# A change to a kernel

A Trainium2 kernel in raw Bass. Each change is traced through the code before it is run; then its result is given, and at the end why.

## The inputs

From the reference program:

~~~python
kernel_name = 'mk_perceiver_d1_seqx_r4_7c4dc3'
~~~

The reference program's inputs, by name, type and shape:

~~~text
x: float32 [1, 128, 256]
ctx_1024: float32 [1, 12544, 256]
L0_xattn_Wq: float32 [256, 256]
L0_xattn_bq: float32 [256]
L0_xattn_Wk: float32 [256, 256]
L0_xattn_bk: float32 [256]
L0_xattn_Wv: float32 [256, 256]
L0_xattn_bv: float32 [256]
L0_attn_w_ln1: float32 [256]
L0_attn_w_ln2: float32 [256]
L0_attn_W_qkvz: float32 [256, 3072]
L0_attn_W_ba: float32 [256, 16]
L0_attn_conv_w: float32 [2048, 4]
L0_attn_dt_bias: float32 [8]
L0_attn_A_log: float32 [8]
L0_attn_gate_norm_w: float32 [128]
L0_attn_W_out: float32 [1024, 256]
L0_attn_W_router: float32 [256, 8]
L0_attn_W_gate_e: float32 [8, 256, 128]
L0_attn_W_up_e: float32 [8, 256, 128]
L0_attn_W_down_e: float32 [8, 128, 256]
L0_ffn_rw1: float32 [256, 1024]
L0_ffn_rb1: float32 [1024]
L0_ffn_rw2: float32 [1024, 8]
L0_ffn_rb2: float32 [8]
L0_ffn_W1: float32 [8, 256, 1024]
L0_ffn_b1: float32 [8, 1024]
L0_ffn_W2: float32 [8, 1024, 256]
L0_ffn_b2: float32 [8, 256]
~~~

## The kernel

This version passes the check below. Parts that the changes do not touch are left out, as marked.

~~~python
from contextlib import ExitStack
import concourse.bass as bass
from concourse import mybir
P = 128
T = 128
D = 256
DC = D // P
S = 12544
GT = 7
NG = S // P // GT
RING = 4
GK = GT * P
HALF = GK // 2
NC = DC * GT
HK, HV = 4, 8
KEY, VAL = HK * P, HV * P
CONV = 2 * KEY + VAL
NCH = CONV // P
E = 8
FF = 1024
# ... lines 21 to 26 stand in the diff
F32 = mybir.dt.float32
F32R = mybir.dt.float32r
# ... lines 29 to 32 left out
def columns(sizes):
    at, out = 0, {}
# ... lines 35 to 45 left out
EARLY_CUTS = (0, EARLY["wq"][0], EARLY["wv"][0], EARLY_N)
# ... lines 47 to 55 left out
def perceiver(nc, early, late, experts, ctx, bv, b2, out):
    with ExitStack() as stack:
# ... lines 58 to 76 left out
        gateT = R2[0:E, 2048:2048 + P]
        b2_sb = sb("b2_sb", D, rows=E)
        psum = stack.enter_context(nc.psum_tensor("psum", [P, 8, 512], F32))
        bank = [psum[:, i, :] for i in range(8)]
# ... lines 81 to 93 left out
        ones = early_at("ones")
        conv_w = early_at("conv_w").rearrange("p (c j) -> p c j", j=4)
# ... lines 96 to 98 left out
        w_qkvz = late_at("qkvz", c=DC)
        w_ba = late_at("ba", c=DC)
        w_out = late_at("out", c=HV)
        w_gate = late_at("gate", c=DC)
        w_up = late_at("up", c=DC)
        w_down = late_at("down", c=E)
# ... lines 105 to 116 left out
        gstrict = R1[:, 3072:4096].rearrange("p (h t) -> p h t", h=HV)
        X = R1[:, 4096:5120].rearrange("p (h t) -> p h t", h=HV)
        Y = R1[:, 5120:6144].rearrange("p (h t) -> p h t", h=HV)
        Bv = R1[:, 6144:7168].rearrange("p (h t) -> p h t", h=HV)
        qkvT = R2[:, 0:2048].rearrange("p (c t) -> p c t", c=NCH)
        squares = R2[:, 2048:3072].rearrange("p (c t) -> p c t", c=2 * HK)
        zs = R2[:, 3072:4096].rearrange("p (h t) -> p h t", h=HV)
# ... lines 124 to 129 stand in the diff
        prodT = R1[:, 3072:4096].rearrange("p (e i) -> p e i", e=E)
        relT = R2[:, 0:1024].rearrange("p (c t) -> p c t", c=FC)
        hT = [R2[:, 4096 + 1024 * i:5120 + 1024 * i].rearrange("p (c t) -> p c t", c=FC) for i in range(2)]
        xn = sb("xn", D)
        xT = sb("xT", D)
# ... lines 135 to 137 left out
        hh = sb("hh", D)
        O = sb("O", D)
        xb = sb("xb", D)
        x1 = sb("x1", D)
        h0, xh = x, xb
        smalls, SMALL_N = columns([
            ("stats", 6), ("mv", 2), ("sd", 2), ("rs", 2), ("qb", 1), ("M", 2), ("mx", 1), ("nb", 1), ("dm", 2),
# ... lines 145 to 151 stand in the diff
            lo, hi = smalls[name]
# ... lines 153 to 166 stand in the diff
        s = {n: sem(n) for n in names}
        ctx_in = [sem(f"ctx_in{r}") for r in range(RING)]
# ... lines 169 to 171 left out
        def _(sp):
            def early_part(i, done):
                at = slice(EARLY_CUTS[i], EARLY_CUTS[i + 1])
                sp.dma_start(E_sb[:, at], early[:, at]).then_inc(s[done], 16)
            early_part(0, "early_in")
            early_part(1, "early2_in")
            sp.dma_start(bv_sb[:, :], bv).then_inc(s["rows_in"], 16)
            sp.dma_start(b2_sb[:, :], b2).then_inc(s["rows_in"], 16)
            ctx_g = ctx.rearrange("(p g t) d -> p g (t d)", p=P, g=NG)
            R1g = R1[:, :].rearrange("p (r n) -> p r n", r=RING)
            def group(g, r):
                sp.dma_start(R1g[:, r, :], ctx_g[:, g, :]).then_inc(ctx_in[r], 16)
# ... lines 184 to 208 left out
        def _(pool):
            nc.gpsimd.memset(s_("eps", 0, 1), LN_EPS).then_inc(s["eps_set"], 1)
            nc.gpsimd.memset(s_("eps", 1, 2), LN_EPS * RMS_EPS).then_inc(s["eps_set"], 1)
            nc.gpsimd.memset(s_("eps", 2, 3), RMS_EPS).then_inc(s["eps_set"], 1)
            nc.gpsimd.memset(s_("eps", 3, 4), 1.0).then_inc(s["eps_set"], 1)
# ... lines 214 to 217 left out
            def ctx_lo_parts(g, r):
                pool.wait_ge(s["ctx_hi"], g + 1)
                nc.gpsimd.tensor_tensor(ctxNv[1][:, r % 2], ring[:, r], ctxNv[0][:, r % 2], ALU.subtract).then_inc(s["ctx_lo"], 1)
# ... lines 221 to 225 left out
            pool.wait_ge(s["pv_done"], NG)
            pool.wait_ge(s["early_in"], 16)
# ... lines 228 to 233 stand in the diff
        @block.tensor
        def _(pe):
            def transposes(pairs, done):
                for o, i in pairs:
                    last = nc.tensor.transpose(o, i, ident)
                last.then_inc(done, 1)
            def wide(o, lhs, rhs, n=DC):
                for c in range(n):
                    last = nc.tensor.matmul(o, lhs(c), rhs(c), start=(c == 0), stop=(c == n - 1))
                return last
            def half(t, c):
                return t[:, c * P:(c + 1) * P]
            def ctx_transposes(g, r, quads):
                for q in quads:
                    if q == 3:
                        pe.wait_ge(s["ctxT_lo"], g * 4 + 1)
                    blocks = range(4 * q, min(4 * q + 4, NC))
                    transposes([(bank[CTX_BANKS[q]][:, (b % 4) * P:(b % 4 + 1) * P],
                                 ring[:, r, b % GT, (b // GT) * P:(b // GT + 1) * P]) for b in blocks],
                               s["ctx_transposed"])
# ... lines 254 to 257 left out
            pe.wait_ge(s["early2_in"], 16)
            pe.wait_ge(s["consts_set"], 4)
            nc.tensor.matmul(bank[3][:, 0:D], sixteenth[:, :], bv_sb[:, :], start=True, stop=True).then_inc(s["bv_ready"], 1)
            pe.wait_ge(s["ln_xT"], 1)
            for m in range(DC):
# ... lines 263 to 269 stand in the diff
            a = EARLY["bk"][0]
            wide(bank[6][:, D:D + 1], lambda c: half(QT, c), lambda c: E_sb[:, a + c:a + c + 1]).then_inc(s["g_ready"], 1)
            def scores(g, first=False):
                if not first:
# ... lines 274 to 288 left out
            def attend(g, r, first=False):
# ... lines 290 to 293 left out
                for i, (t, a, b) in enumerate(terms):
                    if i == 0:
                        pe.wait_ge(s["probsT_lo"], g * 2 + 1)
                    if i == 4 * 3:
                        pe.wait_ge(s["probsT_lo"], g * 2 + 2)
# ... lines 299 to 305 stand in the diff
            ctx_transposes(1, 1, range(4))
            probs_transposes(0, first=True)
# ... lines 308 to 322 left out
            transposes([(half(bank[0], c), half(O, c)) for c in range(DC)], s["o_T"])
            pe.wait_ge(s["o_copied"], 1)
            wide(bank[1][:, 0:D], lambda c: half(OT, c), lambda c: wv[:, c, :]).then_inc(s["att_ready"], 1)
            pe.wait_ge(s["late_in"], 16 * LATE_PARTS)
            pe.wait_ge(s["xz_done"], 1)
# ... lines 328 to 369 stand in the diff
                    if lv == 1:
                        pe.wait_ge(s["x_init"], b + 1)
                    else:
                        pe.wait_ge(s["xy_done"], 2 * (lv - 2) + b + 1)
# ... lines 374 to 378 left out
                    last.then_inc(s["t_mm"], 1)
                for b in range(2):
                    pe.wait_ge(s["t_done"], 2 * (lv - 1) + b + 1)
                    st = steps[lv % 2]
                    for k in range(4):
                        h = 4 * b + k
                        if lv < LEVELS - 1:
                            nc.tensor.matmul(bank[1 + b][:, k * 64:(k + 1) * 64].rearrange("p (n w) -> p n w", w=bs),
                                             Y[:, h, :], st[:, h, :].rearrange("p (n z w) -> p n z w", z=2, w=bs)[:, :, 0, :],
                                             start=True, stop=True)
                        last = nc.tensor.matmul(bank[1 + b][:, 256 + k * 64:256 + (k + 1) * 64].rearrange("p (n w) -> p n w", w=bs),
# ... lines 390 to 395 stand in the diff
                for k in range(4):
                    last = nc.tensor.matmul(bank[3 + b][:, k * P:(k + 1) * P], Y[:, 4 * b + k, :], Bv[:, 4 * b + k, :], start=True, stop=True)
                last.then_inc(s["delta_mm"], 1)
            for b in range(2):
                pe.wait_ge(s["delta_done"], b + 1)
                for k in range(4):
# ... lines 402 to 428 stand in the diff
            pe.wait_ge(s["xf_copied"], 1)
            for b in range(2):
                for k in range(4):
                    n = 4 * b + k
                    last = wide(bank[3 + b][:, k * P:(k + 1) * P], lambda c: rw1[:, c, n * P:(n + 1) * P], lambda c: half(xT, c))
# ... lines 434 to 438 left out
            last.then_inc(s["sc_mm"], 1)
# ... lines 440 to 457 left out
            pe.wait_ge(s["gate_done"], 1)
            nc.tensor.transpose(bank[7][0:E, 0:P], s_("gate"), ident).then_inc(s["gate_T"], 1)
            pe.wait_ge(s["gateT_done"], 1)
            nc.tensor.matmul(bank[0][:, 0:D], gateT[:, :], b2_sb[:, :], start=True, stop=True).then_inc(s["b2_mm"], 1)
        @block.scalar
        def _(act):
            chain = [0]
            def link(ins):
                chain[0] += 1
# ... lines 467 to 472 stand in the diff
            nc.scalar.activation(s_("negA"), early_at("A_log"), ACT.Exp).then_inc(s["exp_tab"], 1)
            act.wait_ge(s["q_ready"], 1)
            a = EARLY["bq"][0]
            for m in range(DC):
                nc.scalar.activation(QT[:, m * P:(m + 1) * P], bank[5][:, m * P:(m + 1) * P], ACT.Identity,
                                     bias=E_sb[:, a + m:a + m + 1]).then_inc(s["q_done"], 1)
            def hi_parts(g, quads, first=False):
                if not first:
                    act.wait_ge(s["scores_ready"], g)
                for q in quads:
                    act.wait_ge(s["ctx_transposed"], g * 4 + (q + 1))
                    n = min(512, NC * P - 512 * q)
                    nc.scalar.activation(ctxT[0][:, 512 * q:512 * q + n], bank[CTX_BANKS[q]][:, 0:n], ACT.Copy).then_inc(s["ctxT_hi"], 1)
            def exps(g, b, first=False):
# ... lines 487 to 490 left out
                nc.scalar.activation(probs[:, :].rearrange("p (z k) -> p z k", z=2), psum[:, 2:4, 0:HALF], ACT.Exp,
                                     bias=s_("nb"), accum_out=s_("rowsum", b, b + 1)).then_inc(s["exp_done"], 1)
# ... lines 493 to 521 left out
            act.wait_ge(s["o_T"], 1)
            nc.scalar.activation(OT[:, :], bank[0][:, 0:D], ACT.Copy).then_inc(s["o_copied"], 1)
# ... lines 524 to 576 stand in the diff
                                     scale=early_at("gate_norm")).then_inc(s["coreT_done"], 1)
            act.wait_ge(s["h_done"], 1)
            link(nc.scalar.activation(scratch[:, :], hh[:, :], ACT.Square, accum_out=s_("sd", 0, 1)))
            nc.scalar.activation(s_("sd", 1, 2), s_("sd", 0, 1), ACT.Sqrt, scale=1.0 / D, bias=s_("eps", 2, 3)).then_inc(s["hsd_done"], 1)
# ... lines 581 to 588 stand in the diff
            act.wait_ge(s["x3_done"], 1)
            nc.scalar.activation(s_("sd", 0, 1), s_("mv", 1, 2), ACT.Sqrt, bias=s_("eps", 0, 1)).then_inc(s["ln3_sd"], 1)
            act.wait_ge(s["sc_in"], 1)
            nc.scalar.activation(s_("th"), s_("dm", 0, 1), ACT.Tanh, scale=0.5).then_inc(s["sc_th"], 1)
            a = EARLY["b1"][0]
            with act.Fori(0, E // SLOTS) as i:
                for j in range(SLOTS):
                    act.wait_ge(s["h_mm"], i * 8 + (2 * j + 1))
                    act.wait_ge(s["y_mm"], i * SLOTS + (j + 1))
                    for k in range(4):
# ... lines 599 to 604 stand in the diff
            chain = [0]
            def link(ins):
                chain[0] += 1
                ins.then_inc(s["dve_chain"], 1)
                dve.wait_ge(s["dve_chain"], chain[0])
# ... lines 610 to 612 left out
            def lo_parts(g, quads):
                for q in quads:
                    dve.wait_ge(s["ctxT_hi"], g * 4 + (q + 1))
                    n = min(512, NC * P - 512 * q)
                    at = slice(512 * q, 512 * q + n)
                    V.tensor_tensor(ctxT[1][:, at], bank[CTX_BANKS[q]][:, 0:n], ctxT[0][:, at], ALU.subtract).then_inc(s["ctxT_lo"], 1)
            V.memset(s_("dummy", 0, 1), 0.0).then_inc(s["y_free"], 2)
            V.memset(s_("dummy", 1, 2), 0.0).then_inc(s["y_mm"], 2)
            V.memset(s_("dummy", 2, 3), 0.0).then_inc(s["acc_done"], 1)
            for j in range(EARLY_SLOTS):
                V.memset(s_("dummy", 3 + j, 4 + j), 0.0).then_inc(slot_in[j], 1)
# ... lines 624 to 627 left out
            V.tensor_scalar(xn[:, :], x, s_("mv", 0, 1), s_("rs", 0, 1), ALU.subtract, ALU.mult).then_inc(s["ln_xn"], 1)
            V.tensor_scalar(s_("w1p"), early_at("w_ln1"), 1.0, None, ALU.add).then_inc(s["dve_chain"], 1)
            V.tensor_scalar(s_("w2p"), early_at("w_ln2"), 1.0, None, ALU.add).then_inc(s["dve_chain"], 1)
            chain[0] += 2
            dve.wait_ge(s["ln_T"], 1)
# ... lines 633 to 639 stand in the diff
            V.tensor_tensor(G[1][:, :], bank[6][:, 0:D], G[0][:, :], ALU.subtract).then_inc(s["g_done"], 1)
            dve.wait_ge(s["g_done"], 3)
            dve.wait_ge(s["consts_set"], 4)
            def maxima(g, b):
                dve.wait_ge(s["scores_ready"], g + 1)
                V.tensor_reduce(s_("mx"), psum[:, 2:4, 0:HALF], mybir.AxisListType.XY, ALU.max).then_inc(s["mx_done"], 1)
                dve.wait_ge(s["mx_done"], g * 2 + 1)
                V.tensor_scalar(s_("M", 1 - b, 2 - b), s_("mx"), s_("qb"), s_("M", b, b + 1), ALU.add, ALU.max).then_inc(s["mx_done"], 1)
                dve.wait_ge(s["mx_done"], g * 2 + 2)
                V.tensor_tensor(s_("dm", b, b + 1), s_("M", b, b + 1), s_("M", 1 - b, 2 - b), ALU.subtract).then_inc(s["dm_done"], 1)
                V.tensor_tensor(s_("nb"), s_("qb"), s_("M", 1 - b, 2 - b), ALU.subtract).then_inc(s["max_ready"], 1)
            def accumulate(g, b):
                dve.wait_ge(s["pv_done"], g + 1)
                dve.wait_ge(s["acc_done"], g + 1)
                V.scalar_tensor_tensor(O[:, :], O[:, :], s_("al", b, b + 1), bank[6][:, 0:D], ALU.mult, ALU.add).then_inc(s["acc_done"], 1)
            def sums(g, b):
                dve.wait_ge(s["exp_done"], g + 1)
                dve.wait_ge(s["alpha_done"], g + 1)
                dve.wait_ge(s["l_done"], g)
                V.scalar_tensor_tensor(s_("l"), s_("l"), s_("al", b, b + 1), s_("rowsum", b, b + 1), ALU.mult, ALU.add).then_inc(s["l_done"], 1)
            def probs_lo_parts(g):
                for q, tiles in ((0, 4), (1, 3)):
# ... lines 662 to 668 stand in the diff
            lo_parts(1, [3])
            probs_lo_parts(0)
# ... lines 671 to 690 left out
            moments(x1[:, :]).then_inc(s["var1_done"], 1)
            dve.wait_ge(s["sd1_done"], 2)
            link(V.reciprocal(s_("rs"), s_("sd")))
            V.tensor_scalar(xn[:, :], x1[:, :], s_("mv", 0, 1), s_("rs", 1, 2), ALU.subtract, ALU.mult).then_inc(s["xz_done"], 1)
            V.tensor_scalar(h0[:, :], x1[:, :], s_("mv", 0, 1), s_("rs", 0, 1), ALU.subtract, ALU.mult).then_inc(s["h0_done"], 1)
            dve.wait_ge(s["xz_T"], 1)
            for c in range(DC):
                last = V.tensor_scalar(xT[:, c * P:(c + 1) * P], bank[0][:, c * P:(c + 1) * P], s_("w1p", c, c + 1), None, ALU.mult)
                if c == 0:
                    link(last)
            last.then_inc(s["xz_copied"], 1)
            dve.wait_ge(s["ba_done"], 1)
# ... lines 703 to 724 stand in the diff
            for h in range(HV):
                last = V.tensor_scalar(gstrict[:, h, :], strict, s_("g", h, h + 1), None, ALU.mult)
                if h < HV - 1:
# ... lines 728 to 745 stand in the diff
                dve.wait_ge(s["gram_done"], b + 1)
                for k in range(4):
# ... lines 748 to 754 left out
                odd = AW[:, 4 * b:4 * b + 4, 0, :].rearrange("p h (n z) -> p h n z", z=2)[:, :, :, 1]
                tmp = delta[:, 4 * b:4 * b + 4, 0:64]
# ... lines 757 to 762 stand in the diff
                bs = 2 ** lv
                st = steps[lv % 2]
                def first(t, b, z):
# ... lines 766 to 768 left out
                for b in range(2):
                    dve.wait_ge(s["t_mm"], 2 * (lv - 1) + b + 1)
                    dve.wait_ge(s["steps_zeroed"], max(2, lv))
                    m = masks[:, lv - 1:lv, :].to_broadcast([P, 4, 64]).rearrange("p h (n w) -> p h n w", w=bs)
                    V.tensor_tensor(first(st, b, 0), four(bank[0 if b == 0 else 7][:, 0:256]), m, ALU.mult).then_inc(s["t_done"], 1)
                for b in range(2):
                    dve.wait_ge(s["xy_mm"], 2 * (lv - 1) + b + 1)
                    if lv < LEVELS - 1:
# ... lines 777 to 813 stand in the diff
                dve.wait_ge(s[tanh_done], 1)
                link(V.tensor_scalar(s_("w", 0, 1), s_("th"), 0.5, 0.5, ALU.mult, ALU.add))
                link(V.tensor_scalar(s_("w", 1, 2), s_("th"), -0.5, 0.5, ALU.mult, ALU.add))
                link(V.tensor_scalar(s_("e1"), s_("e1"), s_("w", 0, 1), None, ALU.mult))
# ... lines 818 to 824 stand in the diff
                for k in range(4):
                    e = 4 * b + k
                    V.scalar_tensor_tensor(prod[:, e, :], gact[:, e, :], s_("route", e, e + 1), bank[5 + b][:, k * P:(k + 1) * P], ALU.mult, ALU.mult)\
# ... lines 828 to 833 left out
            V.tensor_scalar(xn[:, :], O[:, :], s_("mv", 0, 1), s_("rs", 0, 1), ALU.subtract, ALU.mult).then_inc(s["xf_done"], 1)
            dve.wait_ge(s["xf_T"], 1)
            V.tensor_copy(xT[:, :], bank[1][:, 0:D]).then_inc(s["xf_copied"], 1)
            a = EARLY["rb1"][0]
            for b in range(2):
                dve.wait_ge(s["r1_mm"], b + 1)
                for k in range(4):
                    n = 4 * b + k
                    V.tensor_scalar(relT[:, n, :], bank[3 + b][:, k * P:(k + 1) * P], E_sb[:, a + n:a + n + 1], 0.0, ALU.add, ALU.max)\
# ... lines 843 to 849 stand in the diff
            with dve.Fori(0, E // SLOTS) as i:
                for j in range(SLOTS):
                    dve.wait_ge(s["h_mm"], i * 8 + (2 * j + 2))
                    dve.wait_ge(s["y_mm"], i * SLOTS + (j + 1))
                    for k in range(4):
                        last = V.tensor_scalar(hT[j % 2][:, 4 + k, :], bank[4 + 2 * (j % 2)][:, k * P:(k + 1) * P],
                                               E_sb[:, bass.ds(i * (SLOTS * FC) + (a + j * FC + 4 + k), 1)], 0.0, ALU.add, ALU.max)
                    last.then_inc(s["hT2_done"], 1)
                    dve.wait_ge(s["y_mm"], i * SLOTS + (j + 3))
# ... lines 859 to 866 stand in the diff
    k, n = w.shape
# ... lines 868 to 878 left out
    for lv in range(1, LEVELS):
# ... lines 880 to 927 left out
~~~

## The check

Each version is built for the chip and then run in the instruction-level simulator with its race detector on. The run must end, and the outputs must be finite and agree with the reference within bounds. A version can fail by a data race, a semaphore race, a deadlock, NaN or inf, wrong values, a read of memory that it has not written, or a refusal by the build. The simulator fills memory that was never written with NaN and refuses most reads of bytes that still belong to an earlier tile.

## Change 1, to the kernel above

~~~diff
--- before.py
+++ after.py
@@ -21,6 +21,8 @@
 FC = FF // P
 SLOTS = 4
 LEVELS = 7
+CHANNELS = (1, 0, 2, 3)
+V_LEVEL = 3
 CTX_BANKS = (0, 1, 7, 0)
 LN_EPS, RMS_EPS = 1e-5, 1e-6
 NORM = 1.0 / 16.0
@@ -124,6 +126,8 @@
         steps = [R2[:, 4096 + 1024 * i:5120 + 1024 * i].rearrange("p (h t) -> p h t", h=HV) for i in range(2)]
         delta = R2[:, 6144:7168].rearrange("p (h t) -> p h t", h=HV)
         core = R2[:, 7168:8192].rearrange("p (h t) -> p h t", h=HV)
+        rawv = core
+        tap = gstrict
         coreT = R1[:, 2048:3072].rearrange("p (h t) -> p h t", h=HV)
         gact = R1[:, 0:1024].rearrange("p (e i) -> p e i", e=E)
         prod = R1[:, 1024:2048].rearrange("p (e i) -> p e i", e=E)
@@ -145,7 +149,7 @@
             ("al", 2), ("rowsum", 2), ("l", 1), ("rl", 1), ("w1p", DC), ("w2p", DC), ("negA", HV), ("beta", HV),
             ("u", HV), ("au", HV), ("sp", HV), ("g", HV), ("ba", 2 * HV), ("n2", 2 * HK), ("kap", HV), ("ki", HK), ("kn", HK), ("eq", HK),
             ("ms", HV), ("f", HV), ("lg", E), ("top", 8), ("w", 2), ("th", 1), ("idf", 8), ("e1", E), ("e2", E),
-            ("route", E), ("gate", E), ("eps", 4), ("dummy", 8)])
+            ("route", E), ("gate", E), ("eps", 4), ("dummy", 8), ("spare", 2)])
         sm = sb("smalls", SMALL_N)
         topi = sb("topi", 8, U32)
         def s_(name, a=0, b=None):
@@ -153,14 +157,14 @@
             return sm[:, lo + a:(hi if b is None else lo + b)]
         names = """early_in early3_in rows_in late_in out_done
             consts_set eps_set
-            early2_in dve_chain act_chain steps_zeroed y_free credit mx_done dm_done l_done exp_tab m_done y_ident cleared
+            early2_in dve_chain act_chain pool_chain conv_v steps_zeroed y_free credit mx_done dm_done l_done exp_tab m_done y_ident cleared
             ln_var ln_sd ln_xn ln_T ln_xT q_ready q_done g_ready g_done qb_done bv_ready
             ctx_transposed ctxT_hi ctxT_lo ctx_hi ctx_lo probsT_hi scores_ready max_ready exp_done alpha_done probs_transposed probsT_lo pv_done acc_done
             o_T o_copied att_ready
             var1_done sd1_done xz_done xz_T xz_copied ba_done ba_read softplus_in u_ready eau_done ln1p_done g_done2 gs_done
             proj_bank tap0_done conv_done silu_done z_done zs_done
             beta_done sq_done n2_done n2_read kn_in kn_done decay_done dt_done gram_done aw_done vT_done bv_done
-            y_init x_T x_init t_mm t_done xy_mm xy_done delta_mm delta_done o_mm osq_done ms_done f_sd core_done core_T coreT_done
+            y_init x_T x_init t_mm t_done xy_mm xy_done delta_mm delta_done o_mm osq_done ms_done f_sd f_done core_done core_done2 zo_done raw_v core_T coreT_done
             out_mm h_done hsq_done hsd_done x2_done x2_T x2_copied lg_mm th_in th_done route_done gu_mm gact_done prod_done prod_T prodT_done
             moe_mm x3_done ln3_sd xf_done xf_T xf_copied r1_mm rel_done sc_mm sc_in sc_th gate_done gate_T gateT_done b2_mm acc_init
             h_mm hT_done hT2_done y_mm y_added h0_done""".split()
@@ -228,6 +232,18 @@
             nc.gpsimd.tensor_copy(Y, ident.rearrange("p (a t) -> p a t", a=1).to_broadcast([P, HV, P])).then_inc(s["y_ident"], 1)
             for i in range(2):
                 nc.gpsimd.memset(steps[i], 0.0).then_inc(s["steps_zeroed"], 1)
+            for b in range(2):
+                pool.wait_ge(s["raw_v"], b + 1)
+                chunks = slice(2 * HK + 4 * b, 2 * HK + 4 * b + 4)
+                for d in range(4):
+                    w = conv_w[:, chunks, 3 - d:4 - d].to_broadcast([P, 4, T - d])
+                    product = qkvT[:, chunks, :] if d == 0 else tap[:, 4 * b:4 * b + 4, d:T]
+                    nc.gpsimd.tensor_tensor(product, rawv[:, 4 * b:4 * b + 4, 0:T - d], w, ALU.mult).then_inc(s["pool_chain"], 1)
+                    pool.wait_ge(s["pool_chain"], 6 * b + max(1, 2 * d))
+                    if d > 0:
+                        nc.gpsimd.tensor_tensor(qkvT[:, chunks, d:T], qkvT[:, chunks, d:T], product, ALU.add)\
+                            .then_inc(s["conv_v" if d == 3 else "pool_chain"], 1)
+                        pool.wait_ge(s["conv_v"] if d == 3 else s["pool_chain"], b + 1 if d == 3 else 6 * b + 2 * d + 1)
             for lv in range(3, LEVELS):
                 pool.wait_ge(s["xy_mm"], 2 * (lv - 2))
                 nc.gpsimd.memset(steps[lv % 2], 0.0).then_inc(s["steps_zeroed"], 1)
@@ -263,7 +279,7 @@
                 last = wide(half(bank[5], m), lambda c: wq[:, c, m * P:(m + 1) * P], lambda c: half(xT, c))
             last.then_inc(s["q_ready"], 1)
             pe.wait_ge(ctx_in[0], 16)
-            ctx_transposes(0, 0, range(3))
+            ctx_transposes(0, 0, range(2))
             pe.wait_ge(s["q_done"], 2)
             for m in range(DC):
                 wide(half(bank[6], m), lambda c: wkT[:, c, m * P:(m + 1) * P], lambda c: half(QT, c))
@@ -299,7 +315,7 @@
                     last = nc.tensor.matmul(bank[6][:, 0:D], probsT[a][:, t, :], ctxNv[b][:, r % 2, t, :],
                                             start=(i == 0), stop=(i == len(terms) - 1))
                 last.then_inc(s["pv_done"], 1)
-            ctx_transposes(0, 0, [3])
+            ctx_transposes(0, 0, [2, 3])
             pe.wait_ge(s["g_done"], 3)
             scores(0, first=True)
             pe.wait_ge(ctx_in[1], 16)
@@ -328,42 +344,58 @@
             transposes([(half(bank[0], c), half(xn, c)) for c in range(DC)], s["xz_T"])
             pe.wait_ge(s["xz_copied"], 1)
             wide(bank[7][:, 0:2 * HV], lambda c: half(xT, c), lambda c: w_ba[:, c, :]).then_inc(s["ba_done"], 1)
-            for b in range(4):
+            def project(i):
                 for k in range(4):
-                    n = 4 * b + k
-                    last = wide(bank[1 + b][:, k * P:(k + 1) * P], lambda c: w_qkvz[:, c, n * P:(n + 1) * P], lambda c: half(xT, c))
+                    n = 4 * CHANNELS[i] + k
+                    last = wide(bank[1 + i][:, k * P:(k + 1) * P], lambda c: w_qkvz[:, c, n * P:(n + 1) * P], lambda c: half(xT, c))
                 last.then_inc(s["proj_bank"], 1)
-            for b in range(2):
+            def project_z(b):
                 wide(bank[5 + b][:, :], lambda c: half(xT, c),
                      lambda c: w_qkvz[:, c, CONV + 512 * b:CONV + 512 * (b + 1)]).then_inc(s["z_done"], 1)
+            project(0)
+            project(1)
             pe.wait_ge(s["gs_done"], 1)
-            for b in range(2):
-                if b == 1:
-                    pe.wait_ge(s["ba_read"], 1)
+            pe.wait_ge(s["ba_read"], 1)
+            for b in range(2):
                 o = bank[0 if b == 0 else 7]
                 nc.tensor.matmul(o[:, :].rearrange("p (h t) -> p h t", h=4), ident,
                                  negmask.rearrange("p (a t) -> p a t", a=1).to_broadcast([P, 4, P]), start=True, stop=False)
                 for k in range(4):
                     last = nc.tensor.matmul(o[:, k * P:(k + 1) * P], gstrict[:, 4 * b + k, :], tri, start=False, stop=(k == 3))
                 last.then_inc(s["decay_done"], 1)
+            project(2)
+            project(3)
+            pe.wait_ge(s["dt_done"], 1)
             pe.wait_ge(s["sq_done"], 1)
-            pe.wait_ge(s["zs_done"], 2)
-            for c in range(2 * HK):
-                last = nc.tensor.matmul(bank[5][:, c:c + 1], squares[:, c, :], ones[:, 0:1], start=True, stop=True)
-            last.then_inc(s["n2_done"], 1)
+            def lengths(first):
+                for c in range(first, first + HK):
+                    last = nc.tensor.matmul(bank[0][:, c:c + 1], squares[:, c, :], ones[:, 0:1], start=True, stop=True)
+                last.then_inc(s["n2_done"], 1)
+            def gram(k, other):
+                o = bank[1 + k // 2][:, (k % 2) * 256 + other * P:(k % 2) * 256 + (other + 1) * P]
+                return nc.tensor.matmul(o, qkvT[:, HK + k, :], qkvT[:, HK + k if other == 0 else k, :], start=True, stop=True)
+            lengths(HK)
+            for k in range(2):
+                gram(k, 0)
             pe.wait_ge(s["silu_done"], 2)
-            for k in range(HK):
-                o = bank[1 + k // 2][:, (k % 2) * 256:(k % 2) * 256 + 256]
-                nc.tensor.matmul(o[:, 0:P], qkvT[:, HK + k, :], qkvT[:, HK + k, :], start=True, stop=True)
-                last = nc.tensor.matmul(o[:, P:2 * P], qkvT[:, HK + k, :], qkvT[:, k, :], start=True, stop=True)
-                if k % 2:
-                    last.then_inc(s["gram_done"], 1)
-            pe.wait_ge(s["silu_done"], 4)
-            for b in range(2):
-                transposes([(bank[3 + b][:, k * P:(k + 1) * P], qkvT[:, 2 * HK + 4 * b + k, :]) for k in range(4)], s["vT_done"])
+            for k in range(2):
+                last = gram(k, 1)
+            last.then_inc(s["gram_done"], 1)
+            for k in range(2, HK):
+                gram(k, 0)
+                last = gram(k, 1)
+            last.then_inc(s["gram_done"], 1)
+            pe.wait_ge(s["sq_done"], 2)
+            pe.wait_ge(s["kn_in"], 1)
+            lengths(0)
+            project_z(0)
+            pe.wait_ge(s["raw_v"], 2)
             for b in range(2):
                 pe.wait_ge(s["y_init"], b + 1)
-                transposes([(bank[5 + b][:, k * P:(k + 1) * P], Y[:, 4 * b + k, :]) for k in range(4)], s["x_T"])
+                transposes([(bank[3 + b][:, k * P:(k + 1) * P], Y[:, 4 * b + k, :]) for k in range(4)], s["x_T"])
+                if b == 0:
+                    project_z(1)
+            pe.wait_ge(s["n2_read"], 1)
             for lv in range(1, LEVELS):
                 bs = 2 ** lv
                 for b in range(2):
@@ -390,6 +422,11 @@
                                                 st[:, h, :], Y[:, h, :].rearrange("p (n z w) -> p n z w", z=2, w=bs)[:, :, 1, :],
                                                 start=True, stop=True)
                     last.then_inc(s["xy_mm"], 1)
+                if lv == V_LEVEL:
+                    pe.wait_ge(s["zs_done"], 2)
+                    pe.wait_ge(s["silu_done"], 4)
+                    for b in range(2):
+                        transposes([(bank[5 + b][:, k * P:(k + 1) * P], qkvT[:, 2 * HK + 4 * b + k, :]) for k in range(4)], s["vT_done"])
             for b in range(2):
                 pe.wait_ge(s["xy_done"], 2 * (LEVELS - 2) + b + 1)
                 pe.wait_ge(s["bv_done"], 2)
@@ -402,27 +439,36 @@
                     last = nc.tensor.matmul(bank[5 + b][:, k * P:(k + 1) * P], AW[:, 4 * b + k, 1, :], delta[:, 4 * b + k, :], start=True, stop=True)
                 last.then_inc(s["o_mm"], 1)
             for b in range(2):
-                pe.wait_ge(s["core_done"], 4 * b + 4)
+                pe.wait_ge(s["core_done"], b + 1)
+                pe.wait_ge(s["core_done2"], b + 1)
                 transposes([(bank[3 + b][:, k * P:(k + 1) * P], core[:, 4 * b + k, :]) for k in range(4)], s["core_T"])
             for h in range(HV):
                 if h % 4 == 0:
                     pe.wait_ge(s["coreT_done"], h // 4 + 1)
                 last = nc.tensor.matmul(bank[0][:, 0:D], coreT[:, h, :], w_out[:, h, :], start=(h == 0), stop=(h == HV - 1))
             last.then_inc(s["out_mm"], 1)
-            pe.wait_ge(s["x2_done"], 1)
-            transposes([(half(bank[1], c), half(xn, c)) for c in range(DC)], s["x2_T"])
+            pe.wait_ge(s["h_done"], 1)
+            transposes([(half(bank[1], c), half(hh, c)) for c in range(DC)], s["x2_T"])
             pe.wait_ge(s["x2_copied"], 1)
             wide(bank[1][:, D:D + E], lambda c: half(xT, c), lambda c: w_router[:, c, :]).then_inc(s["lg_mm"], 1)
-            for b in range(2):
-                wide(bank[3 + b][:, :], lambda c: half(xT, c), lambda c: w_gate[:, c, 512 * b:512 * (b + 1)]).then_inc(s["gu_mm"], 1)
-                wide(bank[5 + b][:, :], lambda c: half(xT, c), lambda c: w_up[:, c, 512 * b:512 * (b + 1)]).then_inc(s["gu_mm"], 1)
-            for b in range(2):
+            def gate_up(b, o, w):
+                wide(bank[o + b][:, :], lambda c: half(xT, c), lambda c: w[:, c, 512 * b:512 * (b + 1)]).then_inc(s["gu_mm"], 1)
+            def products(b):
                 pe.wait_ge(s["prod_done"], 4 * b + 4)
                 transposes([(bank[3 + b][:, k * P:(k + 1) * P], prod[:, 4 * b + k, :]) for k in range(4)], s["prod_T"])
-            for e in range(E):
-                if e % 4 == 0:
-                    pe.wait_ge(s["prodT_done"], e // 4 + 1)
-                last = nc.tensor.matmul(bank[0][:, 0:D], prodT[:, e, :], w_down[:, e, :], start=(e == 0), stop=(e == E - 1))
+            def downs(b):
+                pe.wait_ge(s["prodT_done"], b + 1)
+                for e in range(4 * b, 4 * b + 4):
+                    last = nc.tensor.matmul(bank[0][:, 0:D], prodT[:, e, :], w_down[:, e, :], start=(e == 0), stop=(e == E - 1))
+                return last
+            gate_up(0, 3, w_gate)
+            gate_up(0, 5, w_up)
+            gate_up(1, 3, w_gate)
+            products(0)
+            gate_up(1, 5, w_up)
+            downs(0)
+            products(1)
+            last = downs(1)
             last.then_inc(s["moe_mm"], 1)
             pe.wait_ge(s["xf_done"], 1)
             transposes([(half(bank[1], c), half(xn, c)) for c in range(DC)], s["xf_T"])
@@ -467,6 +513,8 @@
                 ins.then_inc(s["act_chain"], 1)
                 act.wait_ge(s["act_chain"], chain[0])
             act.wait_ge(s["eps_set"], 4)
+            nc.scalar.activation(s_("spare", 0, 1), s_("eps", 3, 4), ACT.Sqrt).then_inc(s["act_chain"], 1)
+            chain[0] += 1
             act.wait_ge(s["early_in"], 16)
             act.wait_ge(s["ln_var"], 1)
             nc.scalar.activation(s_("sd", 0, 1), s_("mv", 1, 2), ACT.Sqrt, bias=s_("eps", 0, 1)).then_inc(s["ln_sd"], 1)
@@ -524,53 +572,64 @@
             act.wait_ge(s["var1_done"], 1)
             nc.scalar.activation(s_("sd", 0, 1), s_("mv", 1, 2), ACT.Sqrt, bias=s_("eps", 0, 1)).then_inc(s["sd1_done"], 1)
             nc.scalar.activation(s_("sd", 1, 2), s_("mv", 1, 2), ACT.Sqrt, bias=s_("eps", 1, 2), scale=1.0 + RMS_EPS).then_inc(s["sd1_done"], 1)
-            for b in range(4):
-                act.wait_ge(s["proj_bank"], b + 1)
+            link(nc.scalar.activation(s_("spare", 1, 2), s_("eps", 3, 4), ACT.Exp))
+            act.wait_ge(s["u_ready"], 1)
+            link(nc.scalar.activation(s_("au"), s_("u"), ACT.Abs))
+            link(nc.scalar.activation(s_("sp"), s_("au"), ACT.Exp, scale=-1.0))
+            nc.scalar.activation(s_("au"), s_("sp"), ACT.Ln, bias=s_("eps", 3, 4)).then_inc(s["ln1p_done"], 1)
+            for i in range(2):
+                act.wait_ge(s["proj_bank"], i + 1)
                 for k in range(4):
-                    n = 4 * b + k
-                    last = nc.scalar.activation(qkvT[:, n, :], bank[1 + b][:, k * P:(k + 1) * P], ACT.Copy, scale=conv_w[:, n, 3:4])
+                    n = 4 * CHANNELS[i] + k
+                    last = nc.scalar.activation(qkvT[:, n, :], bank[1 + i][:, k * P:(k + 1) * P], ACT.Copy, scale=conv_w[:, n, 3:4])
                 last.then_inc(s["tap0_done"], 1)
-                if b == 1:
-                    act.wait_ge(s["u_ready"], 1)
-                    link(nc.scalar.activation(s_("au"), s_("u"), ACT.Abs))
-                    link(nc.scalar.activation(s_("sp"), s_("au"), ACT.Exp, scale=-1.0))
-                    nc.scalar.activation(s_("au"), s_("sp"), ACT.Ln, bias=s_("eps", 3, 4)).then_inc(s["ln1p_done"], 1)
-            nc.scalar.activation(s_("beta"), s_("ba", 0, HV), ACT.Tanh, scale=0.5).then_inc(s["beta_done"], 1)
-            for b in range(4):
-                act.wait_ge(s["conv_done"], b + 1)
-                q = qkvT[:, 4 * b:4 * b + 4, :]
-                ins = nc.scalar.activation(q, q, ACT.Silu)
-                ins.then_inc(s["silu_done"], 1)
-                if b == 1:
-                    act.wait_ge(s["silu_done"], 2)
-                    nc.scalar.activation(squares, qkvT[:, 0:2 * HK, :], ACT.Square).then_inc(s["sq_done"], 1)
-            for b in range(2):
-                act.wait_ge(s["z_done"], b + 1)
-                nc.scalar.activation(zs[:, 4 * b:4 * b + 4, :], bank[5 + b][:, :].rearrange("p (h t) -> p h t", h=4), ACT.Silu).then_inc(s["zs_done"], 1)
             for b in range(2):
                 act.wait_ge(s["decay_done"], b + 1)
                 nc.scalar.activation(DT[:, 4 * b:4 * b + 4, :], bank[0 if b == 0 else 7][:, :].rearrange("p (h t) -> p h t", h=4),
                                      ACT.Exp).then_inc(s["dt_done"], 1)
+            for i in range(2):
+                act.wait_ge(s["conv_done"], i + 1)
+                at = slice(4 * CHANNELS[i], 4 * CHANNELS[i] + 4)
+                nc.scalar.activation(qkvT[:, at, :], qkvT[:, at, :], ACT.Silu).then_inc(s["silu_done"], 1)
+                act.wait_ge(s["silu_done"], i + 1)
+                nc.scalar.activation(squares[:, at, :], qkvT[:, at, :], ACT.Square).then_inc(s["sq_done"], 1)
+                if i == 0:
+                    nc.scalar.activation(s_("beta"), s_("ba", 0, HV), ACT.Tanh, scale=0.5).then_inc(s["beta_done"], 1)
+                act.wait_ge(s["proj_bank"], 3 + i)
+                nc.scalar.activation(rawv[:, 4 * i:4 * i + 4, :], bank[3 + i][:, :].rearrange("p (h t) -> p h t", h=4), ACT.Copy).then_inc(s["raw_v"], 1)
+            for b in range(2):
+                act.wait_ge(s["x_T"], b + 1)
+                nc.scalar.activation(X[:, 4 * b:4 * b + 4, :], bank[3 + b][:, :].rearrange("p (h t) -> p h t", h=4), ACT.Copy).then_inc(s["x_init"], 1)
+            for b in range(2):
+                act.wait_ge(s["z_done"], b + 1)
+                nc.scalar.activation(zs[:, 4 * b:4 * b + 4, :], bank[5 + b][:, :].rearrange("p (h t) -> p h t", h=4), ACT.Silu).then_inc(s["zs_done"], 1)
+            for b in range(2):
+                act.wait_ge(s["conv_v"], b + 1)
+                at = slice(2 * HK + 4 * b, 2 * HK + 4 * b + 4)
+                nc.scalar.activation(qkvT[:, at, :], qkvT[:, at, :], ACT.Silu).then_inc(s["silu_done"], 1)
             act.wait_ge(s["kn_in"], 1)
             link(nc.scalar.activation(s_("kn"), s_("n2", HK, 2 * HK), ACT.Sqrt, bias=s_("eps", 2, 3)))
             for b in range(2):
                 act.wait_ge(s["vT_done"], b + 1)
                 for k in range(4):
                     h = 4 * b + k
-                    last = nc.scalar.activation(Bv[:, h, :], bank[3 + b][:, k * P:(k + 1) * P], ACT.Copy, scale=s_("kn", h // 2, h // 2 + 1))
+                    last = nc.scalar.activation(Bv[:, h, :], bank[5 + b][:, k * P:(k + 1) * P], ACT.Copy, scale=s_("kn", h // 2, h // 2 + 1))
                 last.then_inc(s["bv_done"], 1)
-            act.wait_ge(s["x_T"], 1)
-            nc.scalar.activation(X[:, 0:4, :], bank[5][:, :].rearrange("p (h t) -> p h t", h=4), ACT.Copy).then_inc(s["x_init"], 1)
-            act.wait_ge(s["x_T"], 2)
-            nc.scalar.activation(X[:, 4:8, :], bank[6][:, :].rearrange("p (h t) -> p h t", h=4), ACT.Copy).then_inc(s["x_init"], 1)
             for b in range(2):
                 act.wait_ge(s["delta_mm"], b + 1)
                 nc.scalar.activation(delta[:, 4 * b:4 * b + 4, :], bank[3 + b][:, :].rearrange("p (h t) -> p h t", h=4), ACT.Copy).then_inc(s["delta_done"], 1)
             for b in range(2):
                 act.wait_ge(s["o_mm"], b + 1)
                 nc.scalar.activation(squares[:, 4 * b:4 * b + 4, :], bank[5 + b][:, :].rearrange("p (h t) -> p h t", h=4), ACT.Square).then_inc(s["osq_done"], 1)
-            act.wait_ge(s["ms_done"], 1)
-            nc.scalar.activation(s_("f"), s_("ms"), ACT.Sqrt).then_inc(s["f_sd"], 1)
+            for b in range(2):
+                act.wait_ge(s["ms_done"], b + 1)
+                nc.scalar.activation(s_("f", 4 * b, 4 * b + 4), s_("ms", 4 * b, 4 * b + 4), ACT.Sqrt).then_inc(s["f_sd"], 1)
+            for b in range(2):
+                act.wait_ge(s["f_done"], b + 1)
+                for k in (2, 3):
+                    h = 4 * b + k
+                    last = nc.scalar.activation(core[:, h, :], core[:, h, :], ACT.Copy, scale=s_("f", h, h + 1))
+                last.then_inc(s["core_done2"], 1)
             for b in range(2):
                 act.wait_ge(s["core_T"], b + 1)
                 nc.scalar.activation(coreT[:, 4 * b:4 * b + 4, :], bank[3 + b][:, :].rearrange("p (h t) -> p h t", h=4), ACT.Copy,
@@ -581,8 +640,10 @@
             act.wait_ge(s["th_in"], 1)
             nc.scalar.activation(s_("th"), s_("dm", 0, 1), ACT.Tanh, scale=0.5).then_inc(s["th_done"], 1)
             for b in range(2):
+                act.wait_ge(s["x2_done"], 1)
                 act.wait_ge(s["gu_mm"], 2 * b + 1)
-                nc.scalar.activation(gact[:, 4 * b:4 * b + 4, :], bank[3 + b][:, :].rearrange("p (h t) -> p h t", h=4), ACT.Silu).then_inc(s["gact_done"], 1)
+                nc.scalar.activation(gact[:, 4 * b:4 * b + 4, :], bank[3 + b][:, :].rearrange("p (h t) -> p h t", h=4), ACT.Silu,
+                                     scale=s_("rs", 0, 1)).then_inc(s["gact_done"], 1)
             for b in range(2):
                 act.wait_ge(s["prod_T"], b + 1)
                 nc.scalar.activation(prodT[:, 4 * b:4 * b + 4, :], bank[3 + b][:, :].rearrange("p (h t) -> p h t", h=4), ACT.Copy).then_inc(s["prodT_done"], 1)
@@ -599,6 +660,8 @@
                         last = nc.scalar.activation(hT[j % 2][:, k, :], bank[3 + 2 * (j % 2)][:, k * P:(k + 1) * P], ACT.Relu,
                                                     bias=E_sb[:, bass.ds(i * (SLOTS * FC) + (a + j * FC + k), 1)])
                     last.then_inc(s["hT_done"], 1)
+            act.wait_ge(s["gate_T"], 1)
+            nc.scalar.activation(gateT[:, :], bank[7][0:E, 0:P], ACT.Copy).then_inc(s["gateT_done"], 1)
         @block.vector
         def _(dve):
             V = nc.vector
@@ -633,7 +696,7 @@
             V.tensor_copy(xT[:, :], bank[4][:, 0:D]).then_inc(s["ln_xT"], 1)
             dve.wait_ge(s["bv_ready"], 1)
             V.tensor_tensor(xb[:, :], bank[3][:, 0:D], x, ALU.add).then_inc(s["g_done"], 1)
-            lo_parts(0, range(3))
+            lo_parts(0, range(2))
             dve.wait_ge(s["g_ready"], 1)
             V.tensor_copy(s_("qb"), bank[6][:, D:D + 1]).then_inc(s["g_done"], 1)
             link(V.tensor_copy(G[0][:, :], bank[6][:, 0:D]))
@@ -662,7 +725,7 @@
                     dve.wait_ge(s["probsT_hi"], g * 2 + (q + 1))
                     V.tensor_tensor(probsT[1][:, 4 * q:4 * q + tiles, :], bank[4 + q][:, 0:tiles * P].rearrange("p (t q) -> p t q", q=T),
                                     probsT[0][:, 4 * q:4 * q + tiles, :], ALU.subtract).then_inc(s["probsT_lo"], 1)
-            lo_parts(0, [3])
+            lo_parts(0, [2, 3])
             maxima(0, 0)
             lo_parts(1, range(3))
             sums(0, 0)
@@ -703,22 +766,6 @@
             V.tensor_copy(s_("ba"), bank[7][:, 0:2 * HV]).then_inc(s["ba_read"], 1)
             dve.wait_ge(s["ba_read"], 1)
             V.tensor_tensor(s_("u"), s_("ba", HV, 2 * HV), early_at("dt_bias"), ALU.add).then_inc(s["u_ready"], 1)
-            def taps(b):
-                dve.wait_ge(s["tap0_done"], b + 1)
-                for d in (1, 2, 3):
-                    for k in range(4):
-                        n = 4 * b + k
-                        last = V.scalar_tensor_tensor(qkvT[:, n, d:T], bank[1 + b][:, k * P:(k + 1) * P - d], conv_w[:, n, 3 - d:4 - d],
-                                                      qkvT[:, n, d:T], ALU.mult, ALU.add)
-                        last.then_inc(s["conv_done" if d == 3 and k == 3 else "dve_chain"], 1)
-                    if d < 3:
-                        chain[0] += 4
-                        dve.wait_ge(s["dve_chain"], chain[0])
-                    else:
-                        chain[0] += 3
-                        dve.wait_ge(s["dve_chain"], chain[0])
-            taps(0)
-            taps(1)
             dve.wait_ge(s["ln1p_done"], 1)
             link(V.scalar_tensor_tensor(s_("sp"), s_("u"), 0.0, s_("au"), ALU.max, ALU.add))
             link(V.scalar_tensor_tensor(s_("g"), s_("sp"), -1.0, s_("negA"), ALU.mult, ALU.mult))
@@ -728,18 +775,27 @@
                     last.then_inc(s["dve_chain"], 1)
             last.then_inc(s["gs_done"], 1)
             chain[0] += HV - 1
-            taps(2)
-            taps(3)
+            def taps(i):
+                dve.wait_ge(s["tap0_done"], i + 1)
+                for d in (1, 2, 3):
+                    for k in range(4):
+                        n = 4 * CHANNELS[i] + k
+                        last = V.scalar_tensor_tensor(qkvT[:, n, d:T], bank[1 + i][:, k * P:(k + 1) * P - d], conv_w[:, n, 3 - d:4 - d],
+                                                      qkvT[:, n, d:T], ALU.mult, ALU.add)
+                        last.then_inc(s["conv_done" if d == 3 and k == 3 else "dve_chain"], 1)
+                    chain[0] += 4 if d < 3 else 3
+                    dve.wait_ge(s["dve_chain"], chain[0])
+            taps(0)
+            taps(1)
             dve.wait_ge(s["beta_done"], 1)
             link(V.tensor_scalar(s_("beta"), s_("beta"), 0.5, 0.5, ALU.mult, ALU.add))
             dve.wait_ge(s["n2_done"], 1)
-            V.tensor_copy(s_("n2"), bank[5][:, 0:2 * HK]).then_inc(s["kn_in"], 1)
+            V.tensor_copy(s_("n2", HK, 2 * HK), bank[0][:, HK:2 * HK]).then_inc(s["kn_in"], 1)
             dve.wait_ge(s["kn_in"], 1)
             link(V.tensor_scalar(s_("ki"), s_("n2", HK, 2 * HK), RMS_EPS, None, ALU.add))
             link(V.reciprocal(s_("ki"), s_("ki")))
             link(V.tensor_tensor(s_("kap").rearrange("p (k r) -> p k r", r=2), s_("beta").rearrange("p (k r) -> p k r", r=2),
                                  s_("ki").rearrange("p (k r) -> p k r", r=1).to_broadcast([P, HK, 2]), ALU.mult))
-            link(V.tensor_scalar(s_("eq"), s_("n2", 0, HK), P * RMS_EPS, P * RMS_EPS * RMS_EPS, ALU.mult, ALU.add))
             dve.wait_ge(s["y_ident"], 1)
             for b in range(2):
                 dve.wait_ge(s["dt_done"], b + 1)
@@ -757,6 +813,9 @@
                 link(V.scalar_tensor_tensor(tmp, odd, -1.0, m0.rearrange("p (a t) -> p a t", a=1).to_broadcast([P, 4, 64]), ALU.mult, ALU.mult))
                 yo = Y[:, 4 * b:4 * b + 4, :].rearrange("p h (n z) -> p h n z", z=2)[:, :, :, 1]
                 V.tensor_tensor(yo, yo, tmp, ALU.add).then_inc(s["y_init"], 1)
+            dve.wait_ge(s["n2_done"], 2)
+            V.tensor_scalar(s_("eq"), bank[0][:, 0:HK], P * RMS_EPS, P * RMS_EPS * RMS_EPS, ALU.mult, ALU.add).then_inc(s["n2_read"], 1)
+            dve.wait_ge(s["n2_read"], 1)
             dve.wait_ge(s["y_init"], 2)
             dve.wait_ge(s["x_init"], 2)
             for lv in range(1, LEVELS):
@@ -777,37 +836,45 @@
                         link(V.tensor_tensor(first(X, b, 0), first(X, b, 0), four(bank[1 + b][:, 0:256]), ALU.subtract))
                     V.tensor_tensor(first(Y, b, 1), first(Y, b, 1), four(bank[1 + b][:, 256:512]), ALU.subtract).then_inc(s["xy_done"], 1)
                 dve.wait_ge(s["xy_done"], 2 * lv)
+            dve.wait_ge(s["zs_done"], 2)
             for b in range(2):
                 dve.wait_ge(s["osq_done"], b + 1)
                 link(V.tensor_reduce(s_("ms", 4 * b, 4 * b + 4), squares[:, 4 * b:4 * b + 4, :], AX, ALU.add))
-            V.scalar_tensor_tensor(s_("ms").rearrange("p (k r) -> p k r", r=2), s_("ms").rearrange("p (k r) -> p k r", r=2), 1.0 / P,
-                                   s_("eq").rearrange("p (k r) -> p k r", r=1).to_broadcast([P, HK, 2]), ALU.mult, ALU.add).then_inc(s["ms_done"], 1)
-            dve.wait_ge(s["f_sd"], 1)
-            link(V.reciprocal(s_("f"), s_("f")))
-            dve.wait_ge(s["zs_done"], 2)
-            for b in range(2):
-                for k in range(4):
+                ms = s_("ms", 4 * b, 4 * b + 4).rearrange("p (k r) -> p k r", r=2)
+                V.scalar_tensor_tensor(ms, ms, 1.0 / P, s_("eq", 2 * b, 2 * b + 2).rearrange("p (k r) -> p k r", r=1).to_broadcast([P, 2, 2]),
+                                       ALU.mult, ALU.add).then_inc(s["ms_done"], 1)
+                V.tensor_tensor(core[:, 4 * b:4 * b + 4, :], bank[5 + b][:, :].rearrange("p (h t) -> p h t", h=4), zs[:, 4 * b:4 * b + 4, :],
+                                ALU.mult).then_inc(s["zo_done"], 1)
+            for b in range(2):
+                dve.wait_ge(s["f_sd"], b + 1)
+                dve.wait_ge(s["zo_done"], b + 1)
+                V.reciprocal(s_("f", 4 * b, 4 * b + 4), s_("f", 4 * b, 4 * b + 4)).then_inc(s["f_done"], 1)
+                dve.wait_ge(s["f_done"], b + 1)
+                for k in range(2):
                     h = 4 * b + k
-                    last = V.scalar_tensor_tensor(core[:, h, :], bank[5 + b][:, k * P:(k + 1) * P], s_("f", h, h + 1), zs[:, h, :], ALU.mult, ALU.mult)
-                    last.then_inc(s["core_done"], 1)
+                    last = V.tensor_scalar(core[:, h, :], core[:, h, :], s_("f", h, h + 1), None, ALU.mult)
+                    if k == 0:
+                        last.then_inc(s["dve_chain"], 1)
+                last.then_inc(s["core_done"], 1)
+                chain[0] += 1
             dve.wait_ge(s["h0_done"], 1)
             dve.wait_ge(s["out_mm"], 1)
             V.tensor_tensor(hh[:, :], bank[0][:, 0:D], h0[:, :], ALU.add).then_inc(s["h_done"], 1)
             dve.wait_ge(s["h_done"], 1)
-            link(V.tensor_tensor(xh[:, :], x1[:, :], hh[:, :], ALU.add))
-            dve.wait_ge(s["hsd_done"], 1)
-            link(V.reciprocal(s_("rs", 0, 1), s_("sd", 1, 2)))
-            V.tensor_scalar(xn[:, :], hh[:, :], s_("rs", 0, 1), None, ALU.mult).then_inc(s["x2_done"], 1)
             dve.wait_ge(s["x2_T"], 1)
             for c in range(DC):
                 last = V.tensor_scalar(xT[:, c * P:(c + 1) * P], bank[1][:, c * P:(c + 1) * P], s_("w2p", c, c + 1), None, ALU.mult)
                 if c == 0:
                     link(last)
             last.then_inc(s["x2_copied"], 1)
-            def gates(out, logits_done, half_tanh, tanh_done):
+            dve.wait_ge(s["hsd_done"], 1)
+            V.reciprocal(s_("rs", 0, 1), s_("sd", 1, 2)).then_inc(s["x2_done"], 1)
+            dve.wait_ge(s["x2_done"], 1)
+            link(V.tensor_tensor(xh[:, :], x1[:, :], hh[:, :], ALU.add))
+            def gates(out, half_tanh, tanh_done, scale):
                 link(V.max(s_("top"), s_("lg")))
                 link(V.max_index(topi[:, :], s_("top"), s_("lg")))
-                V.tensor_tensor(s_("dm", 0, 1), s_("top", 0, 1), s_("top", 1, 2), ALU.subtract).then_inc(s[half_tanh], 1)
+                V.tensor_scalar(s_("dm", 0, 1), s_("top", 0, 1), s_("top", 1, 2), scale, ALU.subtract, ALU.mult).then_inc(s[half_tanh], 1)
                 link(V.tensor_copy(s_("idf"), topi[:, :]))
                 link(V.tensor_scalar(s_("e1"), early_at("iota"), s_("idf", 0, 1), None, ALU.is_equal))
                 link(V.tensor_scalar(s_("e2"), early_at("iota"), s_("idf", 1, 2), None, ALU.is_equal))
@@ -818,7 +885,8 @@
                 return V.scalar_tensor_tensor(out, s_("e2"), s_("w", 1, 2), s_("e1"), ALU.mult, ALU.add)
             dve.wait_ge(s["lg_mm"], 1)
             link(V.tensor_copy(s_("lg"), bank[1][:, D:D + E]))
-            link(gates(s_("route"), "lg_mm", "th_in", "th_done"))
+            link(gates(s_("route"), "th_in", "th_done", s_("rs", 0, 1)))
+            link(V.tensor_scalar(s_("route"), s_("route"), s_("rs", 0, 1), None, ALU.mult))
             for b in range(2):
                 dve.wait_ge(s["gact_done"], b + 1)
                 dve.wait_ge(s["gu_mm"], 2 * b + 2)
@@ -843,7 +911,7 @@
                         .then_inc(s["rel_done"], 1)
             dve.wait_ge(s["sc_mm"], 1)
             link(V.tensor_tensor(s_("lg"), bank[0][:, D:D + E], early_at("rb2"), ALU.add))
-            gates(s_("gate"), "sc_mm", "sc_in", "sc_th").then_inc(s["gate_done"], 1)
+            gates(s_("gate"), "sc_in", "sc_th", 1.0).then_inc(s["gate_done"], 1)
             dve.wait_ge(s["gate_done"], 1)
             a = EARLY["b1"][0]
             gcol = smalls["gate"][0]
@@ -859,8 +927,6 @@
                     V.scalar_tensor_tensor(O[:, :], bank[1 + j % 2][:, 0:D], sm[:, bass.ds(i * SLOTS + (gcol + j), 1)], O[:, :], ALU.mult, ALU.add)\
                         .then_inc(s["y_free"], 1)
                     dve.wait_ge(s["y_free"], i * SLOTS + (j + 3))
-            dve.wait_ge(s["gate_T"], 1)
-            V.tensor_copy(gateT[:, :], bank[7][0:E, 0:P]).then_inc(s["gateT_done"], 1)
             dve.wait_ge(s["b2_mm"], 1)
             V.tensor_tensor(O[:, :], bank[0][:, 0:D], O[:, :], ALU.add).then_inc(s["m_done"], 1)
 def _chunks(w):
~~~

### Trace

1. The hunks in order.
 - Constants: `CHANNELS = (1, 0, 2, 3)` and `V_LEVEL = 3`.
 - Aliases: `rawv = core` (R2 7168:8192) and `tap = gstrict` (R1 3072:4096).
 - `smalls` gains two columns, `spare`. Six semaphores are added: `pool_chain`, `conv_v`, `f_done`, `core_done2`, `zo_done`, `raw_v`.
 - Pool: convolution of the v channels in SBUF.
 - PE: context quads split 2+2; projections reordered; lengths move to bank 0; gram split; x_T in banks 3/4; vT in banks 5/6 at level 3; `hh` transposed unscaled; gate/up/down interleaved.
 - ACT: table-warming activations, early softplus, raw v copies, split squares, half of the core scaling, gateT copy.
 - DVE: taps for q and k only, `eq` from PSUM, `zo`, late `rs`, `gates` with a scale.

2. Pool counts. For b=0, d=0 the product gives `pool_chain` 1, and the wait is max(1,0)=1. For d=1 the product gives 2 (wait 2) and the add gives 3 (wait 3). For d=2 they give 4 and 5. For d=3 the product gives 6 (wait 6), and the add raises `conv_v` to 1 (wait 1). For b=1 the base is 6, and the last product reaches 12. Every wait equals the count so far. The arithmetic is qkvT[t] += w[3-d]*raw[t-d], the removed formula for v. Shapes are [P,4,T-d] throughout. All operands are SBUF, which matters since the Trainium skill's PSUM page bars GpSimd from PSUM; ACT evacuates banks 3 and 4 first.

3. Can `tap` overwrite `gstrict` while the decay matmuls read it? ACT waits `decay_done` 1 and 2 before any `raw_v` increment, and Pool waits `raw_v`. Those reads are over. Is `rawv` still read when DVE writes `core`? Pool reads end at `conv_v` 2, then silu, vT, `bv_done`, delta, `o_mm`, `osq_done`, and DVE waits on that last one. The chain holds. What lived in R2 7168:8192 earlier is partly in omitted lines; nothing printed shows a live user there.

4. Channel mapping: i=0 is chunks 4..7 (k) in bank 1, i=1 is chunks 0..3 (q) in bank 2, i=2 and 3 are v in banks 3 and 4. `tap0` uses `bank[1 + i]` with n = 4*CHANNELS[i]+k, taps match, and `rawv` reads `bank[3 + i]` after `proj_bank` 3+i. Consistent.

5. Does gram reuse a bank too early? gram(0,0) and gram(1,0) write bank 1 after `sq_done` 1, which follows `silu_done` 1, `conv_done` 1 and the last tap read of bank 1. gram(k,1) needs q and waits `silu_done` 2. gram(2..3) write bank 2 after that same wait, so taps(1) is finished. `gram_done` rises after bank 1 and again after bank 2, matching DVE's b+1.

6. Bank 0: decay b=0 is read by ACT up to `dt_done` 1, and PE waits for it before `lengths(HK)`. DVE copies columns 4:8 and raises `kn_in`; PE waits `kn_in` before `lengths(0)`, so write and read do not collide. DVE reads columns 0:4 after `n2_done` 2 and raises `n2_read`, which PE awaits before level 1. Bank 7: `dt_done` 2 precedes y_init b=1, and PE waits for both y_init. `n2` columns 0:4 are no longer written; `eq` takes PSUM directly and `kn` and `ki` use 4:8.

7. Banks 3 to 6. x_T into 3/4 follows `raw_v` 2. z goes to 5/6; vT takes 5/6 after `zs_done` 2. Bv is read from `bank[5 + b]`, and `o_mm` into 5/6 follows `bv_done` 2. DVE's `zo` reads bank 5+b only after `osq_done` b+1, so ACT and DVE do not meet there.

8. Is there a cycle? ACT needs `u_ready` before tap0; DVE supplies it from `ba_done`, which PE raises before projecting. DVE then needs `ln1p_done`, already issued by ACT. PE needs `gs_done`, from DVE. DVE taps need `tap0_done`, from ACT after `proj_bank` 2, issued before PE's `gs_done` wait. `beta_done` comes after the first silu. ACT then waits `proj_bank` 3 and 4, which PE issues straight after decay. PE waits y_init, and DVE gets there on `gram_done`, issued before PE's `kn_in` wait. ACT waits x_T 2, then z_done 2, then `conv_v`. Pool's `steps_zeroed` 3 comes after the convolution, which needs only `raw_v`. At level 3 PE needs `silu_done` 4, independent of DVE levels. No cycle appears.

9. Context split: quads 0,1 then g matmuls then quads 2,3; DVE's lo parts are split identically. Could ACT block in quad 2? It waits `ctx_transposed` 3; the PE work before that needs only `q_done` 2, and the printed ACT lines issue those increments ahead of any hi part. Quad 3 waits `ctxT_lo` 1 for bank 0, which DVE gives from quad 0. ACT's call list is omitted and unchanged.

10. Core: `ms` is split by halves with eq columns 2b:2b+2, heads 4b..4b+3, so k = h//2 agrees. `f` is Sqrt, then reciprocal, `f_done`. DVE scales heads 4b, 4b+1 and ACT 4b+2, 4b+3, after `zo_done` (awaited by DVE before `f_done`). `core_done` and `core_done2` each rise once per half, and PE waits b+1 on both. DVE's `chain[0] += 1` matches the one k=0 increment.

11. Norm moved: the transposed `hh` is scaled by w2p, and rs is applied later. Router order is unchanged by a positive rs; `dm` becomes (top0-top1)*rs; silu takes scale rs; the up factor comes from route*rs. Algebra equal. ACT waits `x2_done` before reading rs. Both scalar operands of `dm` are fp32. In the second call scale 1.0 leaves the old value.

12. Expert order: `gu_mm` 1 = gate 0, 2 = up 0, 3 = gate 1, 4 = up 1, matching 2b+1 and 2b+2. products(0) overwrites bank 3 after `prod_done` 4, hence after gact 0. ACT's gact 1 needs `gu_mm` 3, issued before products(0), so prodT follows. The bank 0 group stays open across products(1), which touches bank 4 only; the skill's zero region is per bank, so its bits survive.

13. The gateT copy on ACT follows its Fori; PE waits `gateT_done` and DVE needs only `b2_mm`. The `spare` activations read eps after `eps_set` 4, and `act_chain` counts the first by `chain[0] += 1`. This closes too.

14. No fault survives. The riskiest access is Pool's write to `tap` over `gstrict`, closed by ACT's `decay_done` waits ahead of `raw_v`; the omitted R2 aliases are the remaining doubt. The forecast is a pass.

Verdict before the run: it passes the check (chance of passing: 84 in 100).

### Result

The version passed the check.

## Why change 1 passed

A near version failed with a data race:

~~~text
PsumBankConflict: PSUM bank conflict (core 0): PE WRITE(psum) and the earlier DVE READ(psum) both use PSUM bank 0, partitions 0-31, and nothing orders them: the earlier instruction is DVE instruction #232 and engine PE is only synchronized with DVE instructions through #230.
Prior Instruction I-2077 : DVE TensorCopy wait:S[n2_done]>=1 out=[dt.float32@smalls_set+97:[[210, 128], [1, 4]]] in=[dt.float32@psum_set+4:[[4096, 128], [1, 4]]]  update:S[kn_in]++1
[cut]
~~~

From that version to this one:

~~~diff
--- before.py
+++ after.py
@@ -387,4 +387,5 @@
             last.then_inc(s["gram_done"], 1)
             pe.wait_ge(s["sq_done"], 2)
+            pe.wait_ge(s["kn_in"], 1)
             lengths(0)
             project_z(0)
~~~

The easiest place to break was PSUM bank 0, which change 1 gives to the squared lengths in two batches. `lengths(HK)` writes columns 4 to 7, and the vector engine reads them with `V.tensor_copy(s_("n2", HK, 2 * HK), bank[0][:, HK:2 * HK]).then_inc(s["kn_in"], 1)`. `lengths(0)` then writes columns 0 to 3 of the same bank.

The columns differ, but the conflict rule is per bank and quadrant: the message names "PSUM bank 0, partitions 0-31", and the Trainium skill's PSUM page says to guard by bank × quadrant, not by address. So the later write must be ordered after the copy.

`pe.wait_ge(s["kn_in"], 1)` does that. The near version lacked only this line. Its remaining wait, `sq_done` 2, comes from the scalar engine's squares and says nothing about the vector copy. The message names that copy as the prior instruction, DVE #232, with PE synchronized only through #230.

The other end is closed too: `eq` reads columns 0 to 3 after `n2_done` 2 and raises `n2_read`, which PE awaits before level 1 writes bank 0 again.

On a chip. No chip run of this version is shown, and a pass in the simulator leaves that open.

The trace in hindsight. The forecast was right. Step 6 decided it: it names the copy, `kn_in` and `lengths(0)`, the pair in the near version's message. The doubt in step 3 about earlier users of R2 7168:8192, and that in step 9 about the scalar engine's omitted calls, rested on left-out lines; the pass settles both for the simulator only.

To carry over. When a change splits one batch of matmuls into two that share a PSUM bank and quadrant, and another engine reads the first without waiting for the second, check that the second batch waits for that read, even where the columns are disjoint.
